# A change to a kernel

A Trainium2 kernel in Tile. Each change is traced through the code before it is run; then its result is given, and at the end why.

## The inputs

From the reference program:

~~~python
kernel_name = 'mk_conv_attn_hybrid_d2_conv_nchw256_99c4c0'
~~~

The reference program's inputs, by name, type and shape:

~~~text
x: float32 [2, 256, 48, 48]
L0_conv_Wq: float32 [256, 256]
L0_conv_bq: float32 [256]
L0_conv_Wk: float32 [256, 256]
L0_conv_bk: float32 [256]
L0_conv_Wv: float32 [256, 256]
L0_conv_bv: float32 [256]
L0_conv_Wp: float32 [64, 2]
L0_conv_bp: float32 [64]
L0_conv_Wfc: float32 [2304, 256]
L0_conv_w1: float32 [256, 1, 3, 3]
L0_conv_w2: float32 [256, 1, 3, 3]
L0_conv_rate1: float32 []
L0_conv_rate2: float32 []
L1_attn_W_in: float32 [1160, 256]
L1_attn_conv_w: float32 [640, 4]
L1_attn_conv_b: float32 [640]
L1_attn_dt_bias: float32 [8]
L1_attn_A_log: float32 [8]
L1_attn_Dp: float32 [8]
L1_attn_gnorm_w: float32 [512]
L1_attn_norm_w: float32 [256]
L1_attn_W_out: float32 [256, 512]
L1_ffn_Wg: float32 [256, 8]
L1_ffn_bg: float32 [8]
L1_ffn_W1: float32 [8, 256, 1024]
L1_ffn_b1: float32 [8, 1024]
L1_ffn_W2: float32 [8, 1024, 256]
L1_ffn_b2: float32 [8, 256]
~~~

## The kernel

This version passes the check below. Parts that the changes do not touch are left out, as marked.

~~~python
from contextlib import ExitStack
import numpy as np
import concourse.bass as bass
import concourse.tile as tile
from concourse import mybir
from concourse._compat import with_exitstack
F32 = mybir.dt.float32
I32 = mybir.dt.int32
AF = mybir.ActivationFunctionType
ALU = mybir.AluOpType
AX = mybir.AxisListType
P = 128
B, C, H, W = 2, 256, 48, 48
N = H * W
NH = C // P
HD = 64
PAD = 3
QR, QC = 8, 16
NRB, NCB = H // QR, W // QC
NKEY = (QR + 2 * PAD) * (QC + 2 * PAD)
NEG = -3.0e38
DI, DS, SH = 512, 64, 8
# ... lines 23 to 25 left out
TB = QR * W
NJ = TB // P
NBLK = N // TB
E, HID = 8, 1024
NHC = HID // P
F32_EPS = float(np.finfo(np.float32).eps)
NT = B * N
REG = NT + P
PADR = E * REG
RW = C + 4
BIG = 2 * P
KBIG, KSML = NT // BIG, NT // P
EARLY = -((-2 * N + E * (BIG - 1)) // BIG)
# ... lines 39 to 44 stand in the diff
        d[name] = (n, n + k)
        n += k
    return d, n
_VEC, NVEC = _columns(
    ("bq", NH), ("bk", NH), ("bv", NH), ("bp", 1), ("wp", 2), ("w1", NH * 9), ("w2", NH * 9), ("norm_w", NH),
    ("gnorm_w", NK), ("conv_w", NM * 4), ("conv_b", NM), ("Dp", NK),
)
_ROW, NROW = _columns(("dt_bias", SH), ("A_log", SH), ("bg", E), ("rate1", 1), ("rate2", 1))
_CST, NCST = _columns(
    ("ident", P), ("le", P), ("lt", P), ("group", P), ("lin", W), ("rank", E), ("tri", E * E), ("base", E),
    ("eid", E), ("kbig", E * KBIG), ("ksml", E * KSML), ("iota", NBIG), ("tok", NJ),
)
def bcast(ap, axis, shape):
    return ap.unsqueeze(axis).to_broadcast(shape)
def grid(ap, r):
    return ap.rearrange("p (r c) -> p r c", r=r)
def together(*streams):
    streams = list(streams)
    while streams:
        for s in list(streams):
            if next(s, StopIteration) is StopIteration:
# ... lines 66 to 70 left out
def part(stream):
    for s in stream:
        yield
        if s is not None:
# ... lines 75 to 77 left out
        pass
class Kernel:
    def __init__(self, ctx, tc, ins, out):
        self.ctx, self.tc, self.nc = ctx, tc, tc.nc
# ... lines 82 to 89 stand in the diff
        self.dram = self.pool("dram", 1, space=bass.MemoryType.DRAM)
        self.const = const = self.pool("const", 1)
        self.small = self.pool("small", 4)
        cst = const.tile([P, NCST], F32, name="cst")
        nc.sync.dma_start(cst, ins["cst"])
        vec = const.tile([P, NVEC], F32, name="vec")
        nc.sync.dma_start(vec, ins["vec"])
        row = const.tile([P, NROW], F32, name="row")
        nc.sync.dma_start(row, ins["row"].to_broadcast([P, NROW]))
        self.c = {k: cst[:, a:b] for k, (a, b) in _CST.items()}
        self.v = {k: vec[:, a:b] for k, (a, b) in _VEC.items()}
        self.r = {k: row[:, a:b] for k, (a, b) in _ROW.items()}
        self.ident = self.c["ident"]
# ... lines 103 to 106 left out
    def rsqrt(self, out, in_, eps, scale=1.0):
# ... lines 108 to 110 left out
        nc.vector.tensor_scalar(t, in_, scale, eps, ALU.mult, ALU.add)
        nc.gpsimd.tensor_tensor(out, t, self.half[:, :k], ALU.pow)
    def project(self, ps, lhs, rhs):
        for k in range(NH):
            self.nc.tensor.matmul(ps, lhsT=lhs(k), rhs=rhs(k), start=k == 0, stop=k == NH - 1)
    def transposes(self, ps, pieces):
        n = 0
        for piece in pieces:
            k = piece.shape[0]
            self.nc.tensor.transpose(ps[: piece.shape[-1], n : n + k], piece, self.ident[:k, :k])
            n += k
    def layer0_setup(self, ctx):
        nc, ins, v, r = self.nc, self.ins, self.v, self.r
        wts = self.pool("l0w", 1, ctx)
        w = {}
        for k in ("Wq", "Wk", "Wv"):
            w[k] = wts.tile([P, NH, C], F32, name=k)
            nc.sync.dma_start(w[k], ins[k].rearrange("(h p) o -> p h o", p=P))
        new = lambda name, shape: wts.tile(shape, F32, name=name)
        bq8, bkp, rbv = (new(k, [P, NH]) for k in ("bq8", "bkp", "rbv"))
        nc.vector.tensor_scalar(bq8, v["bq"], HD ** -0.5, None, ALU.mult)
        nc.vector.tensor_scalar(bkp, v["bk"], v["bp"], None, ALU.add)
        nc.vector.tensor_scalar(rbv, v["bv"], r["rate1"], None, ALU.mult)
        w2r = new("w2r", [P, NH * 9])
        nc.vector.tensor_scalar(w2r, v["w2"], r["rate2"], None, ALU.mult)
        pec, per = new("pec", [P, W]), new("per", [P, H])
        nc.vector.tensor_scalar(pec, self.c["lin"], v["wp"][:, 0:1], None, ALU.mult)
        nc.vector.tensor_scalar(per, self.c["lin"], v["wp"][:, 1:2], None, ALU.mult)
        tap = new("tap", [P, NH * 9, P])
        for i in range(NH * 9):
            nc.gpsimd.tensor_scalar(tap[:, i, :], self.ident, v["w1"][:, i : i + 1], None, ALU.mult)
        self.l0 = dict(w, bq8=bq8, bkp=bkp, rbv=rbv, w2r=w2r, pec=pec, per=per, tap=tap)
        self.values = [self.dram.tile([N, C], F32, name=f"values{b}") for b in range(B)]
        self.img = self.pool("img", 1, ctx)
        self.att = self.pool("att", 2, ctx)
    def group_norm(self, b):
        nc = self.nc
        xn = self.img.tile([P, NH, N], F32, tag="xn", name="xn")
        for h in range(NH):
            x = xn[:, h, :]
            nc.sync.dma_start(x, self.ins["x"][b, h * P : (h + 1) * P, :])
            st = self.small.tile([P, 6, 6], F32, tag="gst", name="gst")
            for i in range(6):
# ... lines 154 to 160 stand in the diff
            d = self.small.tile([P, 1], F32, tag="gd", name="gd")
# ... lines 162 to 168 stand in the diff
            nc.vector.tensor_scalar(x, x, mean, rstd, ALU.subtract, ALU.mult)
            yield
        self.xn = xn
    def spread(self, rows, name, rb, pad, new):
        for i in (rb, rb + 1):
            if i < NRB and name not in rows[i]:
                rows[i][name] = new()
        yield rows[rb][name], slice(pad, pad + QR), slice(0, QR)
        if rb > 0:
            yield rows[rb - 1][name], slice(pad + QR, QR + 2 * pad), slice(0, pad)
        if rb + 1 < NRB:
            yield rows[rb + 1][name], slice(0, pad), slice(QR - pad, QR)
    def taps(self, rb):
        for k in sorted(range(9), key=lambda k: k != 4):
            di, dj = k // 3 - 1, k % 3 - 1
            r0, r1 = max(rb * QR, -di), min((rb + 1) * QR, H - di)
            c0, c1 = max(0, -dj), min(W, W - dj)
            yield k, slice(r0 + di, r1 + di), slice(c0 + dj, c1 + dj), slice(r0 - rb * QR, r1 - rb * QR), slice(c0, c1)
    def layer0_keys(self, b, rb, rows):
        nc, l0 = self.nc, self.l0
        xn, row = self.xn, rows[rb]
        cols = slice(rb * TB, (rb + 1) * TB)
        res = self.res.tile([P, NH, TB], F32, tag="res", name="res")
        nc.sync.dma_start(res, self.ins["x"][b, :, cols].rearrange("(h p) n -> p h n", p=P))
# ... lines 193 to 199 stand in the diff
        nc.sync.dma_start(self.values[b][cols, :].rearrange("(j p) c -> p j c", p=P), val)
        yield
        pe = self.att.tile([P, QR, W], F32, tag="pe", name="pe", bufs=1)
        shape = [P, QR, W]
        nc.gpsimd.tensor_tensor(
# ... lines 205 to 211 stand in the diff
                if i == 0:
                    own = key[:, h, to, :]
                    nc.vector.scalar_tensor_tensor(
                        own, grid(ps[:, :TB], QR), l0["bkp"][:, h : h + 1], pe, ALU.add, ALU.add
                    )
                else:
                    nc.scalar.copy(key[:, h, to, :], own[:, of, :])
        yield
    def layer0_queries(self, rb, rows):
        nc, l0 = self.nc, self.l0
        xn, row = self.xn, rows[rb]
# ... lines 223 to 229 stand in the diff
                AF.Identity, bias=l0["bq8"][:, h : h + 1], scale=HD ** -0.5,
            )
# ... lines 232 to 238 stand in the diff
                    out[:, ro, co], lhsT=l0["tap"][:, 9 * h + k, :], rhs=grid(xn[:, h, :], H)[:, ri, ci],
                    start=i == 0, stop=i == 8,
                )
            new = lambda: self.img.tile([P, NH, QR + 2, W], F32, tag="hid", name="hid", bufs=2)
            for hid, to, of in self.spread(rows, "hid", rb, 1, new):
                nc.scalar.activation(hid[:, h, to, :], out[:, of, :], AF.Relu)
            yield
    def layer0_conv(self, b, rb, row):
        for k, ri, ci, ro, co in self.taps(rb):
            for h in range(NH):
                x = grid(row["res"][:, h, :], QR)[:, ro, co]
                self.nc.vector.scalar_tensor_tensor(
                    x, row["hid"][:, h, ri.start - rb * QR + 1 : ri.stop - rb * QR + 1, ci], self.l0["w2r"][:, 9 * h + k : 9 * h + k + 1], x,
                    ALU.mult, ALU.add,
                )
            yield
        self.nc.sync.dma_start(self.x[b][rb], row["res"])
    def attend(self, b, rb, cb, row):
        nc, l0, att, key = self.nc, self.l0, self.att, row["key"]
        r0, r1 = max(0, rb * QR - PAD), min(H, (rb + 1) * QR + PAD)
        c0, c1 = max(0, cb * QC - PAD), min(W, (cb + 1) * QC + PAD)
        nc_, nkey = c1 - c0, (r1 - r0) * (c1 - c0)
        step = P // nc_ * nc_
        chunks = [(i, min(step, nkey - i)) for i in range(0, nkey, step)]
        mask = att.tile([P, NKEY], F32, tag="mask", name="mask")
        kind = lambda i, n: 0 if i == 0 else 2 if i == n - 1 else 1
        nc.sync.dma_start(mask[:, :nkey], self.ins["amask"][kind(rb, NRB) * 3 + kind(cb, NCB), :, :nkey])
        val = att.tile([P, 3, C], F32, tag="val", name="val")
        values = self.values[b].rearrange("(r c) o -> r c o", r=H)
        for i, (k0, nk) in enumerate(chunks):
            a = r0 + k0 // nc_
            nc.sync.dma_start(val[:nk, i, :], values[a : a + nk // nc_, c0:c1, :])
        prob = att.tile([P, 4, NKEY], F32, tag="prob", name="prob")
# ... lines 272 to 278 stand in the diff
            )
            nc.vector.tensor_tensor_reduce(
                prob[:, a, :nkey], ps[:, :nkey], mask[:, :nkey], 1.0, NEG, ALU.add, ALU.max, top[:, a : a + 1]
# ... lines 282 to 286 left out
        for a in range(4):
            nc.scalar.activation(
                prob[:, a, :nkey], prob[:, a, :nkey], AF.Exp, bias=ntop[:, a : a + 1], accum_out=den[:, a : a + 1]
            )
        rden = self.small.tile([P, 4], F32, tag="rden", name="rden")
        nc.vector.reciprocal(rden, den)
        nc.vector.tensor_scalar(rden, rden, self.r["rate1"], None, ALU.mult)
        for a in range(4):
            nc.scalar.activation(prob[:, a, :nkey], prob[:, a, :nkey], AF.Copy, scale=rden[:, a : a + 1])
        yield
# ... lines 297 to 310 stand in the diff
                    nc.tensor.matmul(
                        po[j * HD : (j + 1) * HD, :P], lhsT=val[:nk, i, a * HD : (a + 1) * HD], rhs=pt[:nk, a, i, :],
                        start=i == 0, stop=i == nch - 1,
                    )
            x = grid(row["res"][:, h, :], QR)[:, :, cb * QC : (cb + 1) * QC]
            nc.vector.scalar_tensor_tensor(x, grid(po[:, :P], QR), l0["rbv"][:, h : h + 1], x, ALU.add, ALU.add)
        yield
    def layer0_rows(self, b):
        yield from self.group_norm(b)
        rows = [{} for _ in range(NRB + 1)]
        for rb in range(NRB + 1):
            streams = []
            if rb < NRB:
                yield from self.layer0_keys(b, rb, rows)
                streams = [self.layer0_queries(rb, rows)]
            if rb > 0:
                r = rows[rb - 1]
                streams += [self.attend(b, rb - 1, 1, r), chain(self.attend(b, rb - 1, 0, r), self.attend(b, rb - 1, 2, r))]
            yield from together(*streams)
            if rb > 0:
                yield from self.layer0_conv(b, rb - 1, rows[rb - 1])
            yield rb
    def mamba_setup(self):
        nc, ins, r, v = self.nc, self.ins, self.r, self.v
        wts = self.pool("l1w", 1)
        new = lambda name, shape: wts.tile(shape, F32, name=name)
        win = new("win", [P, NH, DI + CONV])
        nc.sync.dma_start(win, ins["W_in"][:, : DI + CONV].rearrange("(h p) o -> p h o", p=P))
        wdg = new("wdg", [P, NH, SH + E])
        nc.sync.dma_start(wdg[:, :, :SH], ins["W_in"][:, DI + CONV :].rearrange("(h p) o -> p h o", p=P))
        nc.sync.dma_start(wdg[:, :, SH:], ins["Wg"].rearrange("(h p) o -> p h o", p=P))
        wout = new("wout", [P, NK, C + E])
        nc.sync.dma_start(wout[:, :, :C], ins["W_out"].rearrange("(h p) o -> p h o", p=P))
        na = new("na", [P, SH])
        nc.scalar.activation(na, r["A_log"], AF.Exp)
        nc.vector.tensor_scalar(na, na, -1.0, None, ALU.mult)
        dph = new("dph", [P, NK])
        nc.vector.tensor_scalar(dph, v["Dp"], 0.5, None, ALU.mult)
# ... lines 349 to 355 stand in the diff
                )
            self.project(ps[:, NK * E : (NK + 1) * E], lambda h: self.ones, lambda h: wdg[:, h, SH:])
            nc.vector.tensor_copy(wout[:, :, C:], ps[:, : NK * E].rearrange("p (k e) -> p k e", k=NK))
            sg = new("sg", [P, E])
            nc.vector.tensor_copy(sg, ps[:, NK * E : (NK + 1) * E])
        for k in range(NH):
            for w in (win[:, k, :], wdg[:, k, :SH]):
# ... lines 363 to 369 left out
        self.l1 = dict(win=win, wdg=wdg, wout=wout, na=na, dph=dph, sg=sg, states=states)
        self.cum = self.dram.tile([B * NBLK, NJ * SH, P], F32, name="cum")
        self.state, self.xnt = {}, {}
    def mamba_front(self, b, blk, block):
        nc, l1, small, m = self.nc, self.l1, self.small, self.m
        win, wdg = l1["win"], l1["wdg"]
# ... lines 376 to 388 stand in the diff
        ms = tiny("ms")
        nc.vector.tensor_mul(ms, rs, rs)
        nc.vector.tensor_mul(ms, ms, mv[:, :, 1])
        rr = tiny("rr")
        self.rsqrt(rr, ms, F32_EPS)
        yield
# ... lines 395 to 407 stand in the diff
        yield
        xnt = m.tile([P, NH, 3 + TB], F32, tag="xnt", name="xnt")
        if blk == 0:
            nc.gpsimd.memset(xnt[:, :, 0:3], 0.0)
        else:
# ... lines 413 to 423 stand in the diff
        pdj = pd[:, : NJ * 16].rearrange("p (j s) -> p j s", j=NJ)
        shape = [P, NJ, SH]
        dt = small.tile(shape, F32, tag="dt", name="dt")
        nc.vector.tensor_tensor(dt, pdj[:, :, :SH], bcast(self.r["dt_bias"], 1, shape), ALU.add)
        ga = small.tile([P, NJ, E], F32, tag="ga", name="ga", bufs=3)
        nc.vector.tensor_tensor(ga, pdj[:, :, SH:], bcast(ca, 2, [P, NJ, E]), ALU.mult)
        self.softplus(dt)
# ... lines 431 to 441 stand in the diff
        g = b * NBLK + blk
        nc.sync.dma_start(self.cum[g], cum)
        yield
        xc = m.tile([P, NM, TB], F32, tag="xc", name="xc")
# ... lines 446 to 452 stand in the diff
                scale=wc[:, 4 * i + 3 : 4 * i + 4],
            )
            for k in range(3):
                nc.vector.scalar_tensor_tensor(
                    xc[:, i, :], ps[:, k : k + TB], wc[:, 4 * i + k : 4 * i + k + 1], xc[:, i, :], ALU.mult, ALU.add
                )
            th = m.tile([P, TB], F32, tag="th", name="th")
            nc.scalar.activation(th, xc[:, i, :], AF.Tanh, scale=0.5)
            nc.vector.scalar_tensor_tensor(xc[:, i, :], th, 1.0, xc[:, i, :], ALU.add, ALU.mult)
# ... lines 462 to 465 left out
        rows = m.tile([P, NJ, RW], F32, tag="rows", name="rows")
        gl = small.tile([P, NJ, E], F32, tag="gl", name="gl", bufs=3)
        block.update(
            g=g, xnt=xnt, xc=xc, cc=cc, dt=dt, ncum=a, ga=ga, gl=gl, tr=tr, rows=rows, mean=mv,
# ... lines 470 to 472 left out
    def softplus(self, x):
        nc, small = self.nc, self.small
        e, w, c = (small.tile([P, NJ, SH], F32, tag=f"sp{k}", name=f"sp{k}") for k in range(3))
# ... lines 476 to 478 left out
        nc.vector.tensor_scalar(w, e, 1.0, None, ALU.add)
        nc.vector.tensor_scalar(c, w, -1.0, None, ALU.add)
# ... lines 481 to 485 left out
        nc.vector.scalar_tensor_tensor(x, x, 0.0, w, ALU.max, ALU.add)
    def scan_chunk(self, b, blk, j, block):
        nc, small, l1, m = self.nc, self.small, self.l1, self.m
        xnt, xc, cc, ncum = (block[k] for k in ("xnt", "xc", "cc", "ncum"))
        n = blk * NJ + j
        cols = slice(j * P, (j + 1) * P)
        hp = lambda ap: ap.rearrange("p (s q) -> p s q", s=SH)
        kq = lambda ap: ap.rearrange("p (k q) -> p k q", k=NK)
        row = m.tile([P, SH, P], F32, tag="row", name="row")
        nc.sync.dma_start(
            row.rearrange("p s t -> p (s t)"),
            self.cum[block["g"], j * SH : (j + 1) * SH, :].rearrange("s t -> (s t)").unsqueeze(0).to_broadcast([P, SH * P]),
        )
        ec = m.tile([P, NK, P], F32, tag="ec", name="ec")
        for k in range(2):
            rows = slice(k * DS, (k + 1) * DS)
            nc.scalar.activation(ec[rows], row[rows, k::2, :], AF.Exp, scale=-1.0)
        end = small.tile([P, NK], F32, tag="end", name="end")
        nc.gpsimd.tensor_copy(end, ec[:, :, P - 1])
        mt = row
# ... lines 506 to 512 stand in the diff
        nc.vector.scalar_tensor_tensor(gm, pg[:, 0:P], 0.25, self.c["le"], ALU.mult, ALU.mult)
# ... lines 514 to 520 stand in the diff
        xw = m.tile([P, DI], F32, tag="xw", name="xw", bufs=1)
        nc.gpsimd.tensor_tensor(hp(xw), hp(xd), mt[:, :, P - 1 : P].to_broadcast([P, SH, HD]), ALU.mult)
        nc.vector.tensor_tensor(mt, mt, bcast(gm, 1, [P, SH, P]), ALU.mult)
        if n > 0:
# ... lines 525 to 531 stand in the diff
                lambda i: xnt[:, i, 3 + j * P : 3 + (j + 1) * P],
            )
        z = m.tile([P, DI], F32, tag="z", name="z")
        nc.scalar.activation(z, ps, AF.Tanh, scale=0.5)
# ... lines 536 to 542 stand in the diff
            )
        new = self.state[b] = m.tile([P, NK, DS], F32, tag="state", name="state")
        pst = kq(pst[:, :C])
        if n == 0:
            nc.vector.tensor_copy(new, pst)
        else:
            nc.vector.tensor_tensor(new, old, bcast(end, 2, [P, NK, DS]), ALU.mult)
            nc.vector.tensor_add(new, pst, new)
# ... lines 551 to 557 stand in the diff
                lhsT=xd[:, s * HD : (s + 1) * HD], rhs=mt[:, s, :], start=s < 2, stop=n == 0 and s >= SH - 2,
            )
        yield
        if n > 0:
            for k in range(NK):
                nc.tensor.matmul(
                    py[:, k * P : (k + 1) * P], lhsT=l1["states"][(n - 1) % 2][:, k, :], rhs=m2[:, k, :],
# ... lines 565 to 567 left out
        for k in range(NK):
            nc.vector.scalar_tensor_tensor(
                kq(y)[:, k], xc[:, k, cols], l1["dph"][:, k : k + 1], kq(py)[:, k], ALU.mult, ALU.add
# ... lines 571 to 574 left out
    def mamba_tail(self, j, block):
        nc, l1, small, m = self.nc, self.l1, self.small, self.m
        y, g = block["y", j], block["g"]
        sq = m.tile([P, DI], F32, tag="z", name="sq")
        nc.scalar.activation(sq, y, AF.Square)
# ... lines 580 to 586 stand in the diff
            )
        nc.tensor.matmul(ps[:, C + E : C + E + 1], lhsT=sq[:, :P], rhs=self.ones[:, 0:1], start=True, stop=True)
        rg = small.tile([P, 1], F32, tag="rg", name="rg")
        self.rsqrt(rg, ps[:, C + E : C + E + 1], 1e-5, 1.0 / DI)
        h = block["tr"][:, j, :]
        nc.vector.scalar_tensor_tensor(h, ps[:, :C], rg, h, ALU.mult, ALU.add)
        nc.vector.scalar_tensor_tensor(
            block["gl"][:, j, :], ps[:, C : C + E], rg, block["ga"][:, j, :], ALU.mult, ALU.add
        )
        yield
        t0 = g * TB + j * P
        put = nc.sync.dma_start(self.out[t0 : t0 + P, :], h)
        self.alone(put, "sums", "no tile adds to these tokens yet")
        self.firsts.append(put.ins)
        st = small.tile([P, 6], F32, tag="lst2", name="lst2")
        mv, rs = block["mv2"][:, j, :], block["rs2"][:, j : j + 1]
        nc.vector.bn_stats(st, h)
        nc.vector.bn_aggr(mv, st)
        self.rsqrt(rs, mv[:, 1:2], 1e-5)
        nc.vector.tensor_scalar(block["rows"][:, j, :C], h, mv[:, 0:1], rs, ALU.subtract, ALU.mult)
        if j == NJ - 1:
# ... lines 608 to 612 left out
            nc.vector.tensor_tensor(lg, bcast(dm, 2, shape), bcast(l1["sg"], 1, shape), ALU.mult)
            nc.vector.tensor_add(lg, lg, block["gl"])
            nc.vector.tensor_tensor(lg, lg, bcast(block["rs2"], 2, shape), ALU.mult)
            nc.vector.tensor_tensor(lg, lg, bcast(self.r["bg"], 1, shape), ALU.add)
            self.gate(g, lg, block["rows"])
        yield
    def mamba_blocks(self, b):
        block, tail = {}, iter(())
        yield from self.mamba_front(b, 0, block)
        yield 0
        for blk in range(NBLK):
            nxt = {}
            front = self.mamba_front(b, blk + 1, nxt) if blk + 1 < NBLK else iter(())
            def scan(tail):
                for j in range(NJ):
                    yield from together(self.scan_chunk(b, blk, j, block), tail)
                    tail = self.mamba_tail(j, block)
                self.tail = tail
            yield from together(scan(tail), front)
            tail, block = self.tail, nxt
            if blk + 1 < NBLK:
                yield blk + 1
        yield from tail
    def gate(self, g, lg, rows):
        nc, small = self.nc, self.small
        shape = [P, NJ, E]
        rank = bcast(self.c["rank"], 1, shape)
        def first_max(name, x):
# ... lines 641 to 643 left out
            nc.vector.tensor_tensor(oh, x, bcast(top, 2, shape), ALU.is_equal)
# ... lines 645 to 647 left out
            nc.vector.tensor_tensor(oh, rank, bcast(pick, 2, shape), ALU.is_equal)
            return top, oh, pick
        top1, oh1, pick1 = first_max("1", lg)
        rest = small.tile(shape, F32, tag="rest", name="rest")
        nc.vector.scalar_tensor_tensor(rest, oh1, NEG, lg, ALU.mult, ALU.add)
# ... lines 653 to 659 stand in the diff
        before = small.tile([P, NJ + 1, E], F32, tag="before", name="before")
        nc.vector.tensor_copy(before[:, 0, :], self.base)
        for j in range(NJ):
            nc.vector.tensor_add(before[:, j + 1, :], before[:, j, :], ps[:, (NJ + j) * E : (NJ + j + 1) * E])
        self.base = before[:, NJ, :]
        place = small.tile(shape, F32, tag="place", name="place")
        nc.vector.tensor_tensor(
            place, before[:, :NJ, :], ps[:, 0 : NJ * E].rearrange("p (j e) -> p j e", j=NJ), ALU.add
        )
        slot = small.tile([P, 2, NJ], F32, tag="slot", name="slot")
        for i, oh in enumerate((oh1, oh2)):
            nc.vector.tensor_tensor(oh, oh, place, ALU.mult)
            nc.vector.tensor_reduce(slot[:, i, :], oh, AX.X, ALU.add)
# ... lines 673 to 678 left out
        nc.vector.tensor_scalar(s, e, 1.0, None, ALU.add)
        nc.vector.reciprocal(s, s)
        nc.vector.tensor_copy(rows[:, :, C], s)
        nc.vector.tensor_mul(rows[:, :, C + 1], e, s)
        nc.vector.tensor_copy(rows[:, :, C + 2], pick1)
        nc.vector.tensor_scalar(rows[:, :, C + 3], self.c["tok"], float(g * TB), None, ALU.add)
        for j in range(NJ):
            for i in range(2):
                put = nc.gpsimd.indirect_dma_start(
                    self.xs, bass.IndirectOffsetOnAxis(ap=index[:, i, j : j + 1], axis=0), rows[:, j, :], None
                )
                self.alone(put, "rows", "no two rows go to one place, and none to one that is being read")
                self.puts.append(put.ins)
    def experts_setup(self):
        nc = self.nc
        self.xs = self.dram.tile([PADR + P, RW], F32, name="xs")
        put = nc.sync.dma_start(self.xs[PADR : PADR + P, :], self.ins["pad"])
        self.alone(put, "rows", "apart from all other rows")
        self.pads = [put.ins]
        put = nc.sync.dma_start(self.out[NT : NT + P, :], self.ins["pad"][:, :C])
        self.alone(put, "sums", "apart from all tokens")
        self.base = self.c["base"]
        self.puts, self.firsts, self.last = [], [put.ins], None
        self.used = self.const.tile([P, E], F32, name="used")
        nc.vector.memset(self.used, 0.0)
    def alone(self, put, group, reason):
        self.tc.declare_no_dep(put.ins, group=group, reason=reason)
        self.tc.add_to_no_dep_group(group, put.ins)
    def after(self, put, group, members, reason):
        for i in members:
            self.tc.add_manual_dep(
                put.ins, i.name, mybir.DependencyInfo(mybir.DependencyClass.Sync, mybir.DependencyReason.DATA),
                reason=reason,
            )
        self.tc.declare_no_dep(put.ins, group=group, keep=members, reason=reason)
        self.tc.add_to_no_dep_group(group, put.ins)
    def tables(self, ctx, big, sml):
        nc, c = self.nc, self.c
        tp = self.pool("tab", 1, ctx)
        new = lambda name, shape, dt=F32: tp.tile(shape, dt, name=name)
        cnt = new("cnt", [P, E])
        nc.vector.tensor_sub(cnt, self.base, c["base"])
        def count(name, x, kname, k):
            ge = new(name + "ge", [P, E, k])
            nc.vector.tensor_tensor(ge, bcast(x, 2, [P, E, k]), c[kname].rearrange("p (e k) -> p e k", e=E), ALU.is_ge)
            n = new(name, [P, E])
            nc.vector.tensor_reduce(n, ge, AX.X, ALU.add)
            return n
        def before(name, n):
            t = new(name + "t", [P, E, E])
            nc.vector.tensor_tensor(t, c["tri"].rearrange("p (e f) -> p e f", e=E), bcast(n, 1, [P, E, E]), ALU.mult)
            a = new(name, [P, E])
            nc.vector.tensor_reduce(a, t, AX.X, ALU.add)
            return a
        def tiles(name, n, rows, start, m, spare):
# ... lines 734 to 737 left out
            nc.vector.tensor_scalar(off, a, -float(rows), -float(spare), ALU.mult, ALU.add)
# ... lines 739 to 742 left out
            nc.vector.tensor_tensor(low, bcast(i, 2, shape), bcast(a, 1, shape), ALU.is_ge)
            nc.vector.tensor_tensor(sel, bcast(i, 2, shape), bcast(z, 1, shape), ALU.is_lt)
            nc.vector.tensor_mul(sel, sel, low)
            any_ = new(name + "any", [P, m])
            nc.vector.tensor_reduce(any_, sel, AX.X, ALU.add)
            nc.vector.tensor_tensor(low, sel, bcast(off, 1, shape), ALU.mult)
            first = new(name + "first", [P, m])
            nc.vector.tensor_reduce(first, low, AX.X, ALU.add)
            nc.vector.tensor_tensor(low, sel, bcast(c["eid"], 1, shape), ALU.mult)
            eid = new(name + "eid", [P, m])
            nc.vector.tensor_reduce(eid, low, AX.X, ALU.add)
            step = new(name + "step", [P, m])
            nc.vector.scalar_tensor_tensor(step, i, float(rows), any_, ALU.mult, ALU.mult)
            nc.vector.scalar_tensor_tensor(first, first, float(spare), step, ALU.add, ALU.add)
# ... lines 757 to 760 left out
            nc.vector.tensor_scalar(rank, eid, -1.0, float(E), ALU.mult, ALU.add)
# ... lines 762 to 765 left out
        nc.vector.scalar_tensor_tensor(start, self.used, float(BIG), c["base"], ALU.mult, ALU.add)
# ... lines 767 to 769 left out
        nc.vector.tensor_scalar(used, a, -1.0, float(big), ALU.mult, ALU.add)
        nc.vector.tensor_tensor(used, used, full, ALU.min)
        nc.vector.scalar_tensor_tensor(used, used, 0.0, self.used, ALU.max, ALU.add)
        self.used = used
        if sml:
            rest, start = new("rest", [P, E]), new("start2", [P, E])
            nc.vector.scalar_tensor_tensor(rest, used, -float(BIG), cnt, ALU.mult, ALU.add)
            nc.vector.scalar_tensor_tensor(start, used, float(BIG), c["base"], ALU.mult, ALU.add)
            out.append(tiles("s", count("n", rest, "ksml", KSML), P, start, sml, PADR))
        return out
    def fill(self, ctx):
        ends = self.pool("ends", 1, ctx).tile([1, E], I32, name="ends")
# ... lines 782 to 791 stand in the diff
        return self.tc.issue_after(self.last) if self.last is not None else ExitStack()
    def experts_pools(self, ctx, n):
        self.ew = self.pool("ew", n, ctx)
        self.eh = self.pool("eh", 2, ctx)
    def experts(self, items):
        nc, ins = self.nc, self.ins
        sp, wp, hp = nc.sync, self.ew, self.eh
        def load(table, i, nb):
# ... lines 800 to 802 left out
            with self.queue():
                v = sp.value_load(reg[0:1, 0, i : i + 1], min_val=0, max_val=PADR + P - nb * P)
                get = sp.dma_start(xg[:, :nb, :], self.xs[bass.ds(v, nb * P), :].rearrange("(n p) c -> p n c", p=P))
            waits, self.puts = self.puts, []
            if nb == 1:
                waits, self.pads = waits + self.pads, []
            self.after(get, "rows", waits, "the rows, put there without an order")
            with self.tc.issue_after(get.ins):
                v = sp.value_load(reg[0:1, 1, i : i + 1], min_val=0, max_val=(E - 1) * P)
                self.last = sp.dma_start(w, ins["We"][bass.ds(v, P), :]).ins
            return w, xg, rank[:, i : i + 1], nb
        def run(w, xg, rank, nb):
            n = nb * P
            w1 = w[:, : NH * HID].rearrange("p (k o) -> p k o", k=NH)
            w2 = w[:, NH * HID : NH * HID + NHC * C].rearrange("p (k o) -> p k o", k=NHC)
# ... lines 818 to 824 stand in the diff
                        ps[:, k * n + i * P : k * n + (i + 1) * P], xg[:, i, k * P : (k + 1) * P], self.ident
                    )
            nc.vector.tensor_copy(xt[:, :, :n], ps[:, : NH * n].rearrange("p (k q) -> p k q", k=NH))
            token = hp.tile([P, 2], I32, tag="token", name="token")
            nc.vector.tensor_copy(token[:, :nb], xg[:, :nb, C + 3])
            a = hp.tile([P, 2], F32, tag="a", name="a")
            d = hp.tile([P, 2], F32, tag="d", name="d")
            nc.vector.tensor_scalar(a[:, :nb], xg[:, :nb, C + 2], rank, None, ALU.is_equal)
            nc.vector.tensor_sub(d[:, :nb], xg[:, :nb, C], xg[:, :nb, C + 1])
            nc.vector.tensor_mul(a[:, :nb], a[:, :nb], d[:, :nb])
# ... lines 835 to 841 stand in the diff
                        start=k == 0, stop=k == NH - 1,
                    )
                nc.scalar.activation(hid[:, c, :n], ps[:, :n], AF.Gelu, bias=b1[:, c : c + 1])
                if c % 2:
# ... lines 846 to 852 stand in the diff
                    )
                y = hp.tile([P, C], F32, tag="y", name="y", bufs=4)
                nc.vector.tensor_add(y, po, b2)
                nc.vector.tensor_scalar(y, y, a[:, i : i + 1], None, ALU.mult)
                put = nc.gpsimd.indirect_dma_start(
                    self.out, bass.IndirectOffsetOnAxis(ap=token[:, i : i + 1], axis=0), y, None, compute_op=ALU.add
                )
                self.after(put, "sums", waits, "the tokens themselves, and the sums of the tile before")
                self.firsts.append(put.ins)
                yield
        before = iter(())
        for i, item in enumerate(items):
# ... lines 865 to 872 left out
    def run(self):
# ... lines 874 to 876 left out
        self.x = [self.dram.tile([NBLK, P, NH, TB], F32, name=f"x{b}") for b in range(B)]
        self.res = self.pool("res", 4)
        with ExitStack() as l1:
            self.m = self.pool("m", 2, l1)
            mambas = [self.mamba_blocks(b) for b in range(B)]
            with ExitStack() as l0:
                self.layer0_setup(l0)
                steps = chain(*[self.layer0_rows(b) for b in range(B)])
                total, slots, done = B * (NRB + 1), NBLK + 3, 0
# ... lines 886 to 926 left out
    for a, rb in enumerate((0, 1, NRB - 1)):
# ... lines 928 to 933 left out
def _constants():
# ... lines 935 to 946 left out
    pad = np.zeros((P, RW), np.float32)
    pad[:, C + 3] = NT + i
    return {"cst": cst, "amask": _masks(), "pad": pad}
def _arrays(i):
    i = {k: np.asarray(a) for k, a in i.items()}
    l0 = lambda k: i["L0_conv_" + k]
# ... lines 953 to 955 left out
    taps = lambda a, k: a.reshape(-1, P, k).transpose(1, 0, 2).reshape(P, -1)
# ... lines 957 to 962 left out
    row = {
# ... lines 964 to 980 left out
def kernel(**inputs):
# ... lines 982 to 985 left out
    ins = {
# ... lines 987 to 995 left out
~~~

## The check

Each version is built for the chip and then run in the instruction-level simulator with its race detector on. The run must end, and the outputs must be finite and agree with the reference within bounds. A version can fail by a data race, a semaphore race, a deadlock, NaN or inf, wrong values, a read of memory that it has not written, or a refusal by the build. The simulator fills memory that was never written with NaN and refuses most reads of bytes that still belong to an earlier tile. Tile gives a tile its slot at its first write; tiles of one tag take their slots in the order in which the code first writes them, while other ready work may be reordered; a deadlock over slots is found when the kernel is built.

## Change 1, to the kernel above

~~~diff
--- before.py
+++ after.py
@@ -39,6 +39,10 @@
 NBIG = -((-2 * NT + E * (BIG - 1)) // BIG)
 NSML = (2 * NT + E * (P - 1)) // P - 2 * NBIG
 EW = NH * HID + NHC * C + NHC + C
+BANKS = {}
+for _n, _uses in ((1,"keys conv po"),(2,"att"),(1,"front"),(1,"xbc"),(1,"scan"),(1,"py"),(1,"tail")):
+    for _use in _uses.split():
+        BANKS[_use] = _uses.split()[0], _n
 def _columns(*parts):
     d, n = {}, 0
     for name, k in parts:
@@ -82,8 +86,9 @@
         self.ins, self.out = ins, out
     def pool(self, name, bufs, ctx=None, **kw):
         return (ctx or self.ctx).enter_context(self.tc.tile_pool(name=name, bufs=bufs, **kw))
-    def bank(self, tag="bank"):
-        return self.ps.tile([P, 512], F32, tag=tag, name=tag, bufs=dict(bank=5, slow=3)[tag])
+    def bank(self, use):
+        tag, n = BANKS[use]
+        return self.ps.tile([P, 512], F32, tag=tag, name=tag, bufs=n)
     def setup(self):
         nc, ins = self.nc, self.ins
         self.ps = self.pool("ps", 1, space=bass.MemoryType.PSUM)
@@ -154,7 +159,7 @@
                 nc.vector.bn_stats(st[:, i, :], x[:, i * 384 : (i + 1) * 384])
             mv = self.small.tile([P, 2], F32, tag="gmv", name="gmv")
             nc.vector.bn_aggr(mv, st)
-            ps = self.bank()
+            ps = self.bank("keys")
             nc.tensor.matmul(ps[:, 0:1], lhsT=self.c["group"], rhs=mv[:, 0:1], start=True, stop=True)
             mean = self.small.tile([P, 1], F32, tag="gmean", name="gmean")
             nc.vector.tensor_copy(mean, ps[:, 0:1])
@@ -162,7 +167,7 @@
             nc.vector.tensor_sub(d, mv[:, 0:1], mean)
             vd = self.small.tile([P, 1], F32, tag="gvd", name="gvd")
             nc.vector.scalar_tensor_tensor(vd, d, d, mv[:, 1:2], ALU.mult, ALU.add)
-            ps = self.bank()
+            ps = self.bank("keys")
             nc.tensor.matmul(ps[:, 0:1], lhsT=self.c["group"], rhs=vd, start=True, stop=True)
             rstd = self.small.tile([P, 1], F32, tag="grstd", name="grstd")
             self.rsqrt(rstd, ps[:, 0:1], 1e-5)
@@ -193,7 +198,7 @@
         row["res"] = res
         val = self.att.tile([P, NJ, C], F32, tag="v", name="v", bufs=1)
         for j in range(NJ):
-            ps = self.bank()
+            ps = self.bank("keys")
             tok = slice(rb * TB + j * P, rb * TB + (j + 1) * P)
             self.project(ps[:, :C], lambda k: xn[:, k, tok], lambda k: l0["Wv"][:, k, :])
             nc.scalar.copy(val[:, j, :], ps[:, :C])
@@ -205,7 +210,7 @@
             pe, bcast(l0["pec"], 1, shape), bcast(l0["per"][:, rb * QR : (rb + 1) * QR], 2, shape), ALU.add
         )
         for h in range(NH):
-            ps = self.bank()
+            ps = self.bank("keys")
             self.project(ps[:, :TB], lambda k: l0["Wk"][:, k, h * P : (h + 1) * P], lambda k: xn[:, k, cols])
             new = lambda: self.img.tile([P, NH, QR + 2 * PAD, W], F32, tag="key", name="key", bufs=2)
             for i, (key, to, of) in enumerate(self.spread(rows, "key", rb, PAD, new)):
@@ -223,7 +228,7 @@
         cols = slice(rb * TB, (rb + 1) * TB)
         q = self.att.tile([P, NH, NCB, P], F32, tag="q", name="q")
         for h in range(NH):
-            ps = self.bank()
+            ps = self.bank("keys")
             self.project(ps[:, :TB], lambda k: l0["Wq"][:, k, h * P : (h + 1) * P], lambda k: xn[:, k, cols])
             nc.scalar.activation(
                 q[:, h].rearrange("p b (r c) -> p r b c", r=QR), ps[:, :TB].rearrange("p (r b c) -> p r b c", r=QR, b=NCB),
@@ -232,7 +237,7 @@
         row["q"] = q
         yield
         for h in range(NH):
-            ps = self.bank("slow")
+            ps = self.bank("conv")
             out = grid(ps[:, :TB], QR)
             for i, (k, ri, ci, ro, co) in enumerate(self.taps(rb)):
                 nc.tensor.matmul(
@@ -272,7 +277,7 @@
         top = self.small.tile([P, 4], F32, tag="top", name="top")
         for a in range(4):
             h, rows = a // 2, slice(a % 2 * HD, (a % 2 + 1) * HD)
-            ps = self.bank()
+            ps = self.bank("att")
             nc.tensor.matmul(
                 ps[:, :nkey], lhsT=row["q"][rows, h, cb, :], rhs=key[rows, h, r0 - rb * QR + PAD : r1 - rb * QR + PAD, c0:c1],
                 start=True, stop=True,
@@ -297,14 +302,14 @@
         nch, last = len(chunks), chunks[-1][1]
         pt = att.tile([P, 4, 3, P], F32, tag="pt", name="pt", bufs=1)
         for a in range(4):
-            ps = self.bank()
+            ps = self.bank("att")
             for i, (k0, nk) in enumerate(chunks):
                 nc.tensor.transpose(ps[:nk, i * P : (i + 1) * P], prob[:, a, k0 : k0 + nk], self.ident)
             nc.scalar.copy(pt[:step, a, : nch - 1, :].rearrange("p i q -> p (i q)"), ps[:step, : (nch - 1) * P])
             nc.scalar.copy(pt[:last, a, nch - 1, :], ps[:last, (nch - 1) * P : nch * P])
         yield
         for h in range(NH):
-            po = self.bank()
+            po = self.bank("att")
             for i, (k0, nk) in enumerate(chunks):
                 for j in range(2):
                     a = 2 * h + j
@@ -349,7 +354,7 @@
         with ExitStack() as tmp:
             wo = self.pool("wo", 1, tmp).tile([P, NH, DI], F32, name="wo")
             nc.sync.dma_start(wo, ins["W_outT"].rearrange("(h p) o -> p h o", p=P))
-            ps = self.bank()
+            ps = self.bank("front")
             for k in range(NK):
                 self.project(
                     ps[:, k * E : (k + 1) * E], lambda h: wo[:, h, k * P : (k + 1) * P], lambda h: wdg[:, h, SH:]
@@ -376,13 +381,14 @@
         tiny = lambda name, n=NJ: small.tile([P, n], F32, tag=name, name=name)
         x = self.res.tile([P, NH, TB], F32, tag="res", name="x")
         nc.sync.dma_start(x, self.x[b][blk])
-        pair, one = self.bank("slow"), self.bank("slow")
-        t = [pair[:, :C], pair[:, C:], one[:, :C]]
+        t = m.tile([P, NJ, C], F32, tag="t", name="t", bufs=1)
         st = small.tile([P, NJ, 6], F32, tag="lst", name="lst")
         mv = small.tile([P, NJ, 2], F32, tag="lmv", name="lmv")
         for j in range(NJ):
-            self.transposes(t[j], [x[:, h, j * P : (j + 1) * P] for h in range(NH)])
-            nc.vector.bn_stats(st[:, j, :], t[j])
+            ps = self.bank("front")
+            self.transposes(ps, [x[:, h, j * P : (j + 1) * P] for h in range(NH)])
+            nc.scalar.copy(t[:, j, :], ps[:, :C])
+            nc.vector.bn_stats(st[:, j, :], t[:, j, :])
             nc.vector.bn_aggr(mv[:, j, :], st[:, j, :])
         rs = tiny("lrs")
         self.rsqrt(rs, mv[:, :, 1], 1e-5)
@@ -395,13 +401,13 @@
         nc.vector.tensor_mul(rr, rr, rs)
         un = m.tile([P, NJ, C], F32, tag="un", name="un", bufs=1)
         for j in range(NJ):
-            nc.vector.tensor_scalar(un[:, j, :], t[j], mv[:, j, 0:1], rr[:, j : j + 1], ALU.subtract, ALU.mult)
+            nc.vector.tensor_scalar(un[:, j, :], t[:, j, :], mv[:, j, 0:1], rr[:, j : j + 1], ALU.subtract, ALU.mult)
         r1, nb = tiny("r1"), tiny("nb")
         nc.vector.tensor_scalar(r1, rs, 1.0, None, ALU.add)
         nc.vector.scalar_tensor_tensor(nb, mv[:, :, 0], -1.0, rs, ALU.mult, ALU.mult)
         tr = m.tile([P, NJ, C], F32, tag="tr", name="tr")
         for j in range(NJ):
-            nc.scalar.activation(tr[:, j, :], t[j], AF.Identity, bias=nb[:, j : j + 1], scale=r1[:, j : j + 1])
+            nc.vector.tensor_scalar(tr[:, j, :], t[:, j, :], r1[:, j : j + 1], nb[:, j : j + 1], ALU.mult, ALU.add)
         ca = tiny("ca")
         nc.vector.reciprocal(ca, rr)
         nc.vector.tensor_mul(ca, ca, r1)
@@ -413,11 +419,11 @@
             nc.gpsimd.tensor_copy(xnt[:, :, 0:3], self.xnt[b][:, :, TB:])
         self.xnt[b] = xnt
         for k in range(NH):
-            ps = self.bank()
+            ps = self.bank("front")
             self.transposes(ps, [un[:, j, k * P : (k + 1) * P] for j in range(NJ)])
             nc.scalar.copy(xnt[:, k, 3:], ps[:, :TB])
         yield
-        pd = self.bank()
+        pd = self.bank("front")
         for j in range(NJ):
             cols = slice(3 + j * P, 3 + (j + 1) * P)
             self.project(pd[:, j * 16 : (j + 1) * 16], lambda k: xnt[:, k, cols], lambda k: wdg[:, k, :])
@@ -431,11 +437,11 @@
         a = small.tile(shape, F32, tag="a", name="a")
         nc.vector.tensor_tensor(a, dt, bcast(l1["na"], 1, shape), ALU.mult)
         nc.vector.tensor_scalar(dt, dt, 0.5, None, ALU.mult)
-        ps = self.bank()
+        ps = self.bank("front")
         flat = lambda ap: ap.rearrange("p j s -> p (j s)")
         nc.tensor.matmul(ps[:, : NJ * SH], lhsT=self.c["le"], rhs=flat(a), start=True, stop=True)
         nc.vector.tensor_scalar(flat(a), ps[:, : NJ * SH], -1.0, None, ALU.mult)
-        ps = self.bank()
+        ps = self.bank("front")
         nc.tensor.transpose(ps[: NJ * SH, :P], flat(a), self.ident)
         cum = small.tile([NJ * SH, P], F32, tag="cum", name="cum")
         nc.vector.tensor_copy(cum, ps[: NJ * SH, :P])
@@ -446,7 +452,7 @@
         wc = self.v["conv_w"]
         cc = m.tile([P, TB], F32, tag="cc", name="cc")
         for i in (NM - 1, *range(NM - 1)):
-            ps = self.bank("slow")
+            ps = self.bank("xbc")
             self.project(ps[:, : 3 + TB], lambda k: win[:, k, DI + i * P : DI + (i + 1) * P], lambda k: xnt[:, k, :])
             nc.scalar.activation(
                 xc[:, i, :], ps[:, 3 : 3 + TB], AF.Identity, bias=self.v["conv_b"][:, i : i + 1],
@@ -506,7 +512,7 @@
         for s in range(SH):
             nc.vector.tensor_scalar(mt[:, s, :], row[:, s, :], ncum[:, j, s : s + 1], 0.0, ALU.subtract, ALU.max)
         nc.scalar.activation(mt, mt, AF.Exp, scale=-1.0)
-        pg = self.bank()
+        pg = self.bank("scan")
         nc.tensor.matmul(pg[:, 0:P], lhsT=xc[0:DS, NM - 1, cols], rhs=cc[0:DS, cols], start=True, stop=True)
         nc.tensor.transpose(pg[:, P : P + DS], xc[0:DS, NM - 1, cols], self.ident[:DS, :DS])
         gm = m.tile([P, P], F32, tag="gm", name="gm")
@@ -514,7 +520,7 @@
         btt = m.tile([P, DS], F32, tag="btt", name="btt")
         nc.scalar.activation(btt, pg[:, P : P + DS], AF.Copy, scale=0.5)
         yield
-        ps = self.bank()
+        ps = self.bank("scan")
         self.transposes(ps, [xc[:, k, cols] for k in range(NK)])
         xd = m.tile([P, DI], F32, tag="xd", name="xd")
         nc.vector.tensor_tensor(hp(xd), hp(ps), bcast(block["dt"][:, j, :], 2, [P, SH, HD]), ALU.mult)
@@ -525,7 +531,7 @@
             m2 = ec
             nc.gpsimd.tensor_tensor(m2, bcast(cc[:, cols], 1, [P, NK, P]), ec, ALU.mult)
         yield
-        ps = self.bank()
+        ps = self.bank("scan")
         for k in range(NK):
             self.project(
                 ps[:, k * P : (k + 1) * P], lambda i: l1["win"][:, i, k * P : (k + 1) * P],
@@ -536,7 +542,7 @@
         nc.vector.scalar_tensor_tensor(z, z, 1.0, ps, ALU.add, ALU.mult)
         yield
         old = self.state.get(b)
-        pst = self.bank()
+        pst = self.bank("scan")
         for k in range(2):
             nc.tensor.matmul(
                 pst[k * DS : (k + 1) * DS, :C], lhsT=btt, rhs=hp(xw)[:, k::2, :], start=True, stop=True
@@ -551,7 +557,7 @@
         for k in range(2):
             rows = slice(k * DS, (k + 1) * DS)
             nc.scalar.activation(l1["states"][n % 2][rows, :, rows], new[rows], AF.Copy, scale=0.5)
-        py = self.bank("slow")
+        py = self.bank("py")
         for s in range(SH):
             nc.tensor.matmul(
                 py[s % 2 * HD : (s % 2 + 1) * HD, s // 2 * P : (s // 2 + 1) * P],
@@ -580,7 +586,7 @@
         nc.gpsimd.tensor_add(sq[:, :C], sq[:, :C], sq[:, C:])
         nc.gpsimd.tensor_add(sq[:, :P], sq[:, :P], sq[:, P:C])
         yield
-        ps = self.bank()
+        ps = self.bank("tail")
         for k in range(NK):
             nc.tensor.matmul(
                 ps[:, : C + E], lhsT=y[:, k * P : (k + 1) * P], rhs=l1["wout"][:, k, :], start=k == 0, stop=k == NK - 1
@@ -653,7 +659,7 @@
         top2, oh2, _ = first_max("2", rest)
         both = small.tile(shape, F32, tag="both", name="both")
         nc.vector.tensor_add(both, oh1, oh2)
-        ps = self.bank()
+        ps = self.bank("tail")
         flat = both.rearrange("p j e -> p (j e)")
         nc.tensor.matmul(ps[:, 0 : NJ * E], lhsT=self.c["lt"], rhs=flat, start=True, stop=True)
         nc.tensor.matmul(ps[:, NJ * E : 2 * NJ * E], lhsT=self.ones, rhs=flat, start=True, stop=True)
@@ -782,10 +788,8 @@
         self.nc.vector.tensor_copy(ends, self.base[0:1, :])
         sp = self.nc.sync
         for e in range(E):
-            with self.queue():
-                v = sp.value_load(ends[0:1, e : e + 1], min_val=e * REG, max_val=e * REG + NT)
-                put = sp.dma_start(self.xs[bass.ds(v, P), :], self.ins["pad"])
-            self.last = put.ins
+            v = sp.value_load(ends[0:1, e : e + 1], min_val=e * REG, max_val=e * REG + NT)
+            put = sp.dma_start(self.xs[bass.ds(v, P), :], self.ins["pad"])
             self.alone(put, "rows", "apart from all rows, and none has read them yet")
             self.pads.append(put.ins)
     def queue(self):
@@ -818,7 +822,7 @@
             b1 = w[:, NH * HID + NHC * C : NH * HID + NHC * C + NHC]
             b2 = w[:, EW - C :]
             xt = hp.tile([P, NH, BIG], F32, tag="xt", name="xt")
-            ps = self.bank()
+            ps = self.bank("att")
             for k in range(NH):
                 for i in range(nb):
                     nc.tensor.transpose(
@@ -835,7 +839,7 @@
             nc.vector.tensor_add(a[:, :nb], a[:, :nb], xg[:, :nb, C + 1])
             hid = hp.tile([P, NHC, BIG], F32, tag="hid", name="hid")
             for c in range(NHC):
-                ps = self.bank()
+                ps = self.bank("att")
                 for k in range(NH):
                     nc.tensor.matmul(
                         ps[:, :n], lhsT=w1[:, k, c * P : (c + 1) * P], rhs=xt[:, k, :n],
@@ -846,7 +850,7 @@
                     yield
             waits, self.firsts = self.firsts, []
             for i in range(nb):
-                po = self.bank("slow")[:, :C]
+                po = self.bank("po")[:, :C]
                 for c in range(NHC):
                     nc.tensor.matmul(
                         po, lhsT=hid[:, c, i * P : (i + 1) * P], rhs=w2[:, c, :], start=c == 0, stop=c == NHC - 1
~~~

### Trace

1. Hunks in order.
- Module level: `BANKS` maps each use to a tag (the first word of its group) and a slot count.
- `bank(use)`: replaces tags `bank` (5 slots) and `slow` (3 slots) with tags from `BANKS`.
- `group_norm`, `layer0_keys` and the q projection: one-slot tag `keys`.
- `layer0_queries` convolution: use `conv`, which maps to tag `keys`.
- `attend`: scores, transposes and `po` on `att`, two slots.
- `mamba_setup` and `mamba_front`: `front`, one slot. `pair` and `one` give way to an SBUF tile `t` of tag `t`, and `tr` moves from ScalarE to VectorE.
- Convolution input: `xbc`, one slot. `scan_chunk`: `scan`, one slot, and `py`, one slot. `mamba_tail` and `gate`: `tail`, one slot.
- `fill`: the `queue()` wrapper and `self.last = put.ins` go.
- `experts.run`: `att` for transposes and hidden, `po` (tag `keys`) for the second product.

2. Bank count. The groups give keys 1, att 2, front 1, xbc 1, scan 1, py 1, tail 1, which is 8. Each tile is [128, 512] F32, 2 KiB, one bank. The Trainium skill's PSUM page gives 8 banks per partition, so 8 fit exactly. Every argument used (`keys`, `conv`, `po`, `att`, `front`, `xbc`, `scan`, `py`, `tail`) is a key of `BANKS`. Closed.

3. The new `t`. Each of the NJ = 3 trips transposes two [128,128] pieces into columns 0..255 of a `front` bank; `nc.scalar.copy(t[:, j, :], ps[:, :C])` writes `t`; bn_stats, `un` and `tr` read it afterwards. ScalarE reading PSUM and VectorE reading SBUF are legal. `tr` is x*r1 + nb, the same value that Identity gave with scale r1 and bias nb. Growth is 3*256*4 = 3072 bytes per partition; no total can be formed, as pool sizes are partly left out. The one `front` slot is freed after each copy, and the copy needs only `t`, whose earlier block ends with `tr`. The earlier block's `tr` waits only on its own statistics. No cycle found here.

4. `scan`, one slot, four tiles per chunk. `pg` is freed by `gm` and `btt`; the transposed `ps` by `xd`; the z `ps` by `z`; `pst` by `new`. Does any of those readers need a later `scan` tile? `gm` needs `pg` and a constant; `xd` needs `dt`; `z` is complete in itself; `new` needs `old` and `end`. None does. `py` stays open over a yield, but its last matmuls need `m2` and `states`, made before or from the previous chunk. Closed for one batch; the interleaving of batches stands in lines left out.

5. `keys` in `layer0_keys`. `ps` for h is read by the `own` operation only, since later copies read `own[:, of, :]`, not `ps`. So although a copy into a new `key` tile may wait for an old `key` slot, the bank is already free. Is the same true of the convolution? There the loop is:
`for hid, to, of in self.spread(rows, "hid", rb, 1, new):`
`nc.scalar.activation(hid[:, h, to, :], out[:, of, :], AF.Relu)`.
Every one of its activations reads `out`, the PSUM bank. This needs a trace.

6. `hid` slots. `new` gives tag `hid`, `bufs=2`. `spread` makes rows rb and rb+1 when missing, and yields own, then the row block above, then the one below.
- rb = 0, h = 0: hid0 and hid1 are made. The activations write hid0 and then hid1, so both slots are taken. The `out` of h = 0 is freed. h = 1 likewise writes hid0 and hid1.
- rb = 1, h = 0: hid2 is made. `out`(h=0) is read into hid1, into the bottom border of hid0, and into the top border of hid2. The last is the first write of hid2 and needs a `hid` slot. Both are held: hid1 is needed by later work, and hid0 is the next to be released.

7. What frees hid0? All its accessors. These include the rb = 1, h = 1 activation that writes `hid0[:, 1, 9:10]`, and `layer0_conv(b, 0, ...)`, which reads both h. For di = 1 the row range is `ri` = 1..9, so hid rows 2..10 with the border row 9; for h = 1 that row comes from the rb = 1, h = 1 bank. So hid0 cannot be released before `out`(rb=1, h=1) has been computed.

8. What does `out`(rb=1, h=1) need? A slot of its tag. Before, `self.bank("slow")` had 3 slots, so the h = 1 product could take another bank while h = 0's waited, and the cycle was open. Now `self.bank("conv")` resolves to `("keys", 1)`. The one slot is held by `out`(h=0) until its third activation, the one into hid2, has run.

9. The cycle: the first matmul of `out`(1, h=1) waits for the release of `out`(1, h=0); that release waits for the activation into hid2; that waits for the slot of hid0; that waits for the h = 1 activation into hid0; that reads `out`(1, h=1). Can reordering of ready work break it? No link is a priority choice: each is a data or slot dependency. Could hid2 take hid1's slot instead? hid1 is written again by the h = 1 activation of rb = 1, from the same blocked bank, so it is no freer. Could another `keys` tile intervene and help? There is only one slot, and `out`(h=0) holds it. `yield` after each h lets other streams issue, but none of them can release that bank.

10. Is rb = 1 surely reached? `layer0_rows` runs rb from 0 to NRB with NRB = 48/8 = 6, and `streams = [self.layer0_queries(rb, rows)]` for rb < 6. rb = 1 comes in the first batch. The cycle needs no special interleaving.

11. The rest, briefly. `fill` drops only an issue-order hint; its writes keep `alone` and enter `self.pads`, which the loads of single tiles wait on in `after`. `po` shares `keys`, but its readers only add `b2`. The `att` tiles of `attend` are freed by mask, copy or residual operations that need no later `att` tile. `tail` is freed by `rg`, `h` and `gl`, and in `gate` by `before` and `place`. No earlier fault found.

12. Weighing. The bank count fits and the operands are legal, so nothing printed points to a refusal for space. The slot cycle of steps 6 to 9 is certain on every schedule and is met in the build, when slots are allocated, before any values exist. Forecast: a deadlock over the single `keys` bank and the two `hid` slots.

Verdict before the run: it deadlocks (chance of passing: 4 in 100).

### Result

The version deadlocked.

~~~text
DeadlockException: Deadlock detected!
Tile res_1216 (needed by I-1217, InstDMACopy from kernel.py::197) is waiting for a slot of tag 'res' (without tag= or offset=, a tile's tag is its name) of pool 'res' (bufs=4); all of that tag's slots are held by res_236, res_301, res_594, res_905.
Tile xn_2631 (needed by I-2632, InstDMACopy from kernel.py::156) is waiting for a slot of tag 'xn' (without tag= or offset=, a tile's tag is its name) of pool 'img' (bufs=1); all of that tag's slots are held by xn_185.
Tile val_511 (needed by I-512, InstDMACopy from kernel.py::275) is waiting for a slot of tag 'val' (without tag= or offset=, a tile's tag is its name) of pool 'att' (bufs=2); all of that tag's slots are held by val_343, val_363.
Tile key_322 (needed by I-325, InstTensorCopy from kernel.py::223) is waiting for a slot of tag 'key' (without tag= or offset=, a tile's tag is its name) of pool 'img' (bufs=2); all of that tag's slots are held by key_257, key_258.
Tile pe_921 (needed by I-922, InstTensorTensor from kernel.py::209) is waiting for a slot of tag 'pe' (without tag= or offset=, a tile's tag is its name) of pool 'att' (bufs=1); all of that tag's slots are held by pe_610.
Tile mask_654 (needed by I-655, InstDMACopy from kernel.py::270) is waiting for a slot of tag 'mask' (without tag= or offset=, a tile's tag is its name) of pool 'att' (bufs=2); all of that tag's slots are held by mask_509, mask_634.
Tile keys_422 (needed by I-423, InstMatmult from kernel.py::243) is waiting for a slot of tag 'keys' (without tag= or offset=, a tile's tag is its name) of pool 'ps' (bufs=1); all of that tag's slots are held by keys_380.
Tile hid_390 (needed by I-393, InstActivation from kernel.py::249) is waiting for a slot of tag 'hid' (without tag= or offset=, a tile's tag is its name) of pool 'img' (bufs=2); all of that tag's slots are held by hid_285, hid_286.
[cut]
~~~

## Trying a fix

Steps 6 to 9 found one cycle: `keys_422` waits for `keys_380`, and `hid_390` for `hid_285` and `hid_286`. Border copies must read `own`, so that the bank goes free early.

Step 11 missed a second. `val_511` waits for `val_343` and `val_363`, likely the first two attend streams, whose `po` products have not run. In lockstep, stream A fills `pt` (`bufs=1`) and yields; B's four transposes precede A's `po` in code. B's copies need A's `pt` slot, so B holds both `att` banks; A's `po`, which frees `pt`, comes behind. Five banks covered four blocked transposes plus `po`; `att` has two. No `att` or `pt` line is printed: the message is cut. Dropping the yield puts A's `po` first, without more memory.

~~~diff
--- before.py
+++ after.py
@@ -246,6 +246,10 @@
                 )
             new = lambda: self.img.tile([P, NH, QR + 2, W], F32, tag="hid", name="hid", bufs=2)
-            for hid, to, of in self.spread(rows, "hid", rb, 1, new):
-                nc.scalar.activation(hid[:, h, to, :], out[:, of, :], AF.Relu)
+            for i, (hid, to, of) in enumerate(self.spread(rows, "hid", rb, 1, new)):
+                if i == 0:
+                    own = hid[:, h, to, :]
+                    nc.scalar.activation(own, out, AF.Relu)
+                else:
+                    nc.scalar.copy(hid[:, h, to, :], own[:, of, :])
             yield
     def layer0_conv(self, b, rb, row):
@@ -308,5 +312,4 @@
             nc.scalar.copy(pt[:step, a, : nch - 1, :].rearrange("p i q -> p (i q)"), ps[:step, : (nch - 1) * P])
             nc.scalar.copy(pt[:last, a, nch - 1, :], ps[:last, (nch - 1) * P : nch * P])
-        yield
         for h in range(NH):
             po = self.bank("att")
~~~

Each convolution bank now ends with one activation into a `hid` tile that in code order already has its slot, or at rb = 0 takes a free one; the copies into the next `hid` tile read SBUF. Each `pt` is consumed before the next stream writes one, so two `att` banks suffice. No tile or bank is added and the values stay equal. The risks are the 3072 bytes of `t`, the changed interleaving, and a slot cycle across batches or experts in left-out lines. Chance of passing: 82 in 100.

The patched version passed the check.

The patched version passed, so the two hunks together close every slot cycle; it was not run on a chip. Neither hunk ran alone, so the `pt` cycle is not proven by itself; its lockstep order also rests on the body of `together` and on lines of `attend`, which are partly left out. The patch cures the fault and keeps all bank counts, but gives up the point between a stream's `pt` copies and its `po` where other streams could issue. Two `pt` slots were another place for a fix, which at this tile size takes 4*3*128*4 = 6144 more bytes per partition. "at rb = 0 takes a free one" fits the first batch; in the second, that slot may wait for earlier work.

## Why change 1 failed

The rule is Tile's slot rule, stated with the check: a slot comes at the first write, and tiles of one tag are first written in code order. A tile whose release waits for a later tile of its own tag therefore needs enough slots for both, and for the tiles of that tag between them that are still held. The three slots of "slow" protected the convolution before the change, and the five of "bank" protected `attend`. The same rule covers the second cycle, likely from the printed code, where the later tile belongs to the stream run in step.

On a chip. The build stops while the instructions are being ordered, so no program exists and nothing reaches a chip.

The trace in hindsight. Steps 6 to 9 decided it and hold. Step 11 has a false sentence: attend's `att` tiles are said to be freed by operations "that need no later `att` tile", but the copies into the one-slot `pt` can wait for the other stream's `po`. Step 3 says that the earlier `tr` "waits only on its own statistics", but its first write also waits for one of two `tr` slots. Step 4 left the interleaving of batches to unprinted lines. The pass of the patched version shows that neither of these last two closes a slot cycle.

To carry over. When a shared PSUM tag is split into tags with fewer slots, list for each tile every operation that frees it, and check whether any of them first writes, or waits for an operation that first writes, a tile of another full tag whose release needs a later tile of the same PSUM tag, across streams run in step too.
